# A change to a kernel

A Trainium2 kernel in Tile for eight cores. Each change is traced through the code before it is run; then its result is given, and at the end why.

## The inputs

From the reference program:

~~~python
kernel_name = 'mk_adj_resnorm_d1_adj_r2_1f7e69'
_drawn_inputs = setup_float32
def setup_float32(seed: int=0):
    np.random.seed(seed)
    _w = jnp.asarray
    def _rec_inputs():
        import jax
        import jax.numpy as jnp
        _gk = jax.random.key(0)
        x = -0.0001071 + 1.001 * jax.random.normal(jax.random.fold_in(_gk, 1), (8, 1500, 64), jnp.float32)
        _w = (1.0 + jnp.arange(1500, dtype=jnp.float32)) ** (-0.5)
        _w = _w / _w.mean()
        _pij = jnp.clip(0.0106667 * _w[:, None] * _w[None, :], 0.0, 1.0)
        _a = jax.random.uniform(jax.random.fold_in(_gk, 2), (8, 1500, 1500)) < _pij
        _af = _a.astype(jnp.float32)
        adj = _af
        return (x, adj)
    x, adj = _rec_inputs()
    def _L0_gnn_setup():
        import jax, jax.numpy as jnp
        import numpy as np
        B, N, F = (2, 1500, 64)
        H, OUT, ATT = (4, 16, 16)
        DENSITY = 0.01
        key = jax.random.key(0)
        ks = jax.random.split(key, 6)
        h = jax.random.normal(ks[0], (B, N, F), dtype=jnp.float32)
        a = (jax.random.uniform(ks[1], (B, N, N)) < DENSITY).astype(jnp.float32)
        glorot = lambda k, shape: jax.random.uniform(k, shape, jnp.float32, -1.0, 1.0) * jnp.sqrt(6.0 / (shape[-2] + shape[-1]))
        kernel = glorot(ks[2], (H, F, OUT))
        attention_kernel = glorot(ks[3], (H, F, ATT))
        attention_kernel_2 = glorot(ks[4], (H, F, ATT))
        bias = jax.random.normal(ks[5], (1, 1, H, OUT), dtype=jnp.float32) * 0.01
        return {'h': h, 'a': a, 'kernel': kernel, 'attention_kernel': attention_kernel, 'attention_kernel_2': attention_kernel_2, 'bias': bias}
    _L0_gnn_all = _L0_gnn_setup()
    _L0_gnn_in = {k: v for k, v in _L0_gnn_all.items() if k in ('kernel', 'attention_kernel', 'attention_kernel_2', 'bias')}
    del _L0_gnn_all
    return {'x': x, 'adj': adj, 'L0_gnn_kernel': _L0_gnn_in['kernel'], 'L0_gnn_attention_kernel': _L0_gnn_in['attention_kernel'], 'L0_gnn_attention_kernel_2': _L0_gnn_in['attention_kernel_2'], 'L0_gnn_bias': _L0_gnn_in['bias']}
def setup_float32(seed=0):
    import zlib
    import numpy as np
    out = dict(_drawn_inputs(seed))
    spreads = {}
    factors = {'L0_gnn_bias': 7.56}
    for name, (base, spread) in spreads.items():
        noise = np.random.default_rng([zlib.crc32(name.encode()), seed]).standard_normal(out[name].shape)
        drawn = base * np.exp(spread * noise) if base else spread * noise
        out[name] = jnp.asarray(drawn.astype(out[name].dtype))
    for name, factor in factors.items():
        out[name] = (out[name] * factor).astype(out[name].dtype)
    return out
def setup_inputs():
    return {k: jnp.asarray(v).astype(jnp.bfloat16) for k, v in setup_float32(0).items()}
~~~

## The kernel

This version passes the check below.

~~~python
import concourse.bass as bass
import concourse.tile as tile
from concourse import mybir
F32 = mybir.dt.float32
BF16 = mybir.dt.bfloat16
ACTF = mybir.ActivationFunctionType
OP = mybir.AluOpType
AX = mybir.AxisListType
ET = mybir.EngineType
N = 1500
NT = 12
CH = [(0, 512), (512, 512), (1024, 476)]
MS = [min(128 * t, N - 128) for t in range(NT)]
PSC = 2.0 ** -11
ESC = 0.2 / PSC
def input_shard_spec():
    b = ("core_a", "core_b", "hbm")
    return {"x": (b, None, None), "adj": (b, None, None)}
def _units():
    pats = {
        0: [2, 2, "ft0", 2, 2, "fo1", 2, 2, "ft1", 2, 2, "fo2", 2, 2, "ft2", 2, 2, 2, "fs1", 2, 2, 2, "fs2",
            2, 2, 2, 1, 2, 2, 2, 1, 2],
        1: [2, 2, 1, 2, 2, 2, 1, 2, 2, 2, "T0", 2, 2, 2, 1, 2, 2, 2, 1, 2, 2, 2, 1, 2, 2, 2, 1, 2],
        2: [2, 2, 1, 2, 2, 2, 1, 2, 2, 2, "T1", 2, 2, 2, 1, 2, 2, 2, 1, 2, 2, 2, 1, 2, 2, 2, 1, 2],
    }
    units = []
    for c in range(3):
        heads = [(t, h) for t in range(NT) for h in (0, 2, 1, 3)]
        for it in pats[c]:
            if isinstance(it, int):
                take, heads = heads[:it], heads[it:]
                if take:
                    units.append(("H", c, take))
            elif it[0] == "T":
                units.append(("T", int(it[1])))
            else:
                units.append(("P", it[:2], int(it[2])))
        while heads:
            take, heads = heads[:2], heads[2:]
            units.append(("H", c, take))
    return units
def kernel(tc, ins, outs):
    nc = tc.nc
    x, adj = ins["x"], ins["adj"]
    kern, k1, k2, bias = (ins["L0_gnn_kernel"], ins["L0_gnn_attention_kernel"],
                          ins["L0_gnn_attention_kernel_2"], ins["L0_gnn_bias"])
    out = outs[0]
    with (
        tc.sbuf_pool(name="const", bufs=1) as cp,
        tc.sbuf_pool(name="work", bufs=3) as wp,
        tc.sbuf_pool(name="fin", bufs=2) as fp,
        tc.psum_pool(name="z2", bufs=3) as z2p,
        tc.psum_pool(name="z1", bufs=1) as z1p,
        tc.psum_pool(name="ap", bufs=1) as ap_,
        tc.manual_schedule(engines={ET.PE, ET.Activation, ET.DVE}),
    ):
        xn = cp.tile([128, 3, 4, 64], BF16, name="xn")
        ws = cp.tile([65, 4, 32], BF16, name="ws")
        wo = cp.tile([65, 4, 32], BF16, name="wo")
        wf = cp.tile([65, 4, 32], BF16, name="wf")
        nc.vector.memset(ws[:], 0.0)
        nc.vector.memset(wo[:], 0.0)
        nc.vector.memset(wf[:], 0.0)
        nc.sync.dma_start(out=xn[:, 0:2].rearrange("p c j f -> p c (j f)"),
                          in_=x[0, 0:1024, :].rearrange("(c p j) f -> p c (j f)", c=2, j=4))
        nc.sync.dma_start(out=wo[0:64, :, 0:16], in_=k2[:, :, :].rearrange("h f d -> f h d"))
        nc.sync.dma_start(out=ws[0:64, :, 0:16], in_=k1[:, :, :].rearrange("h f d -> f h d"))
        nc.sync.dma_start(out=xn[0:119, 2], in_=x[0, 1024:1500, :].rearrange("(p j) f -> p j f", j=4))
        nc.gpsimd.dma_start(out=wf[0:64, :, 0:16], in_=kern[:, :, :].rearrange("h f d -> f h d"))
        nc.gpsimd.dma_start(out=wf[64:65, :, 0:16], in_=bias[0, :, :, :])
        at = cp.tile([128, NT, 1504], BF16, name="at")
        atx = cp.tile([128, NT, 16], BF16, name="atx")
        first = [(0, 1), (1, 4), (4, 8), (8, 11)]
        rest = [(0, 4), (4, 8), (8, 11)]
        for ci, (n0, n1) in enumerate(((0, 512), (512, 1024), (1024, 1488))):
            for b0, b1 in (first if ci == 0 else rest):
                nc.sync.dma_start_transpose(out=at[:, b0:b1, n0:n1], in_=adj[0, n0:n1, 128 * b0:128 * b1])
            nc.sync.dma_start_transpose(out=at[:, 11:12, n0:n1], in_=adj[0, n0:n1, N - 128:N])
        nc.sync.dma_start_transpose(out=atx[:, 0:11, :], in_=adj[0, N - 16:N, 0:1408])
        nc.sync.dma_start_transpose(out=atx[:, 11:12, :], in_=adj[0, N - 16:N, N - 128:N])
        warm = cp.tile([128, 512], BF16, name="warm")
        nc.vector.memset(warm[:], 0.0)
        idb = cp.tile([128, 128], BF16, name="idb")
        nc.gpsimd.memset(idb[:], 0.0)
        nc.gpsimd.affine_select(out=idb[:], in_=idb[:], compare_op=OP.not_equal, fill=1.0, base=0,
                                pattern=[[-1, 128]], channel_multiplier=1)
        cc4 = cp.tile([128, 4], F32, name="cc4")
        nc.gpsimd.memset(cc4[:], 0.0)
        nc.gpsimd.affine_select(out=cc4[:], in_=cc4[:], compare_op=OP.not_equal, fill=-1.0625, base=-16,
                                pattern=[[-32, 4]], channel_multiplier=1)
        nc.gpsimd.tensor_copy(at[:, :, 1488:1500], atx[:, :, 4:16])
        ccol = cp.tile([128, 1], F32, name="ccol")
        nc.vector.reduce_sum(ccol[:], cc4[:], axis=AX.X)
        mask = [cp.tile([128, 1], F32, name=f"mask{i}") for i in range(2)]
        for i in range(2):
            for q in range(4):
                nc.vector.memset(mask[i][32 * q:32 * q + 32], 1.0 if q % 2 == i else 0.0)
        eshift = cp.tile([128, 1], F32, name="eshift")
        nc.vector.memset(eshift[:], ESC)
        epsc = cp.tile([128, 1], F32, name="epsc")
        nc.vector.memset(epsc[:], 1e-5)
        mhalf = cp.tile([128, 4], F32, name="mhalf")
        nc.vector.memset(mhalf[:], -0.5)
        nc.vector.memset(wo[64:65, :, 16:17], 1.0)
        nc.vector.memset(wf[64:65, :, 16:17], 1.0)
        xT = [cp.tile([65, 512], BF16, name=f"xT{c}") for c in range(3)]
        for c in range(3):
            nc.vector.memset(xT[c][64:65, :], 1.0)
        tb = cp.tile([65, 128], BF16, name="tb")
        fs1 = [cp.tile([128, 512], BF16, name=f"fs1{c}") for c in range(3)]
        fs2 = [cp.tile([128, 512], BF16, name=f"fs2{c}") for c in range(3)]
        fo = [[cp.tile([128, 512], BF16, name=f"fo{i}{c}") for c in range(3)] for i in range(2)]
        ft = [cp.tile([128, 4, 4, 32], BF16, name=f"ft{c}") for c in range(3)]
        res = [cp.tile([128, 4, 64], BF16, name=f"res{c}") for c in range(3)]
        nc.gpsimd.memset(res[2][:], 0.0)
        tl = cp.tile([128, 1], F32, name="tl")
        nc.scalar.activation(tl[:], epsc[:], ACTF.Exp, scale=-1.0)
        def flat(wt_):
            return wt_[:].rearrange("f h d -> f (h d)")
        wz = z2p.tile([128, 2, 512], F32, name="wz", tag="z2")
        def fill(n):
            for i in range(n):
                nc.tensor.matmul(wz[:, i % 2, :], lhsT=warm[:, 0:128], rhs=warm[:], start=True, stop=True)
        fill(6)
        pta = z1p.tile([64, 2, 128], BF16, name="pta", tag="z1")
        ptb = z2p.tile([64, 2, 128], BF16, name="ptb", tag="z2")
        pt12 = ap_.tile([64, 2, 4, 128], BF16, name="pt12", tag="agg")
        def trx(c, pt, js):
            w4 = CH[c][1] // 4
            for i, j in enumerate(js):
                nc.tensor.transpose(pt[:, i, 0:w4], xn[0:w4, c, j, :], idb[0:w4, 0:w4])
        def evx(eng, c, pt, js):
            w4 = CH[c][1] // 4
            o = xT[c][0:64, 0:4 * w4].rearrange("f (p j) -> f j p", j=4)[:, js[0]:js[-1] + 1]
            eng(o, pt[:, 0:len(js), 0:w4])
        def proj(dst, w_, c):
            w = CH[c][1]
            nc.tensor.matmul(dst[:, 0:w], lhsT=flat(w_), rhs=xT[c][:, 0:w], start=True, stop=True)
        def mkfs2(c):
            w = CH[c][1]
            nc.gpsimd.tensor_scalar(fs2[c][:, 0:w], fs1[c][:, 0:w], 0.25, ccol[:], OP.mult, OP.add)
        trx(0, pta, (0, 1))
        trx(0, ptb, (2, 3))
        trx(1, pt12[:, 0], range(4))
        evx(nc.vector.tensor_copy, 0, pta, (0, 1))
        evx(nc.scalar.copy, 0, ptb, (2, 3))
        pp0 = z2p.tile([128, 512], F32, name="pp0", tag="z2")
        pp1 = z1p.tile([128, 512], F32, name="pp1", tag="z1")
        proj(pp0, ws, 0)
        proj(pp1, wo, 0)
        trx(2, pt12[:, 1], range(4))
        nc.scalar.mul(fs1[0][:], pp0[:], PSC)
        nc.vector.tensor_scalar_mul(fo[0][0][:, 0:128], pp1[:, 0:128], mask[0][:])
        nc.vector.tensor_scalar_mul(fo[1][0][:, 0:128], pp1[:, 0:128], mask[1][:])
        mkfs2(0)
        def late0():
            nc.scalar.activation(fo[0][0][:, 128:512], pp1[:, 128:512], ACTF.Copy, scale=mask[0][:])
            nc.scalar.activation(fo[1][0][:, 128:512], pp1[:, 128:512], ACTF.Copy, scale=mask[1][:])
            evx(nc.scalar.copy, 1, pt12[:, 0], range(4))
            nc.vector.tensor_scalar_mul(tb[64:65, :], wf[64:65].rearrange("f h d -> f (h d)"), 1e-30)
        units = _units()
        U = len(units)
        s1 = [k for k, u in enumerate(units) if u[0] == "H" and len(u[2]) == 1]
        onact = set(s1[:-1])
        st = [dict() for _ in units]
        agg = [None] * 3
        asb = [None] * 3
        pending = []
        def mslice(t):
            if t < 11:
                return t // 4, 128 * (t % 4)
            return 2, MS[11] - 1024
        def emit_S(k):
            u = units[k]
            if u[0] == "H":
                _, c, hs = u
                w = CH[c][1]
                z = (z2p if len(hs) == 2 else z1p).tile([128, len(hs), 512], F32, name="z", tag=f"z{len(hs)}")
                st[k]["z"] = z
                for i, (t, h) in list(enumerate(hs)) * (3 if 1 < k < 14 else 2 if 1 < k < 28 else 1):
                    fc, o = mslice(t)
                    nc.tensor.matmul(z[:, i, 0:w], lhsT=fo[h % 2][fc][64 * (h // 2):64 * (h // 2) + 64, o:o + 128],
                                     rhs=fs1[c][64 * (h // 2):64 * (h // 2) + 64, 0:w], start=True, stop=True)
            elif u[0] == "P":
                z = z1p.tile([128, 512], F32, name="pz", tag="z1")
                st[k]["z"] = z
                if u[1] == "ft":
                    g = u[2]
                    for q in range(4):
                        fc, o = mslice(4 * g + q)
                        nc.tensor.matmul(z[:, 128 * q:128 * q + 128], lhsT=xT[fc][:, o:o + 128], rhs=flat(wf),
                                         start=True, stop=True)
                else:
                    proj(z, wo if u[1] == "fo" else ws, u[2])
            else:
                c = u[1]
                T = z1p.tile([128, 4, 4, 32], BF16, name="T", tag="z1")
                st[k]["z"] = T
                transT(c, T)
        def amask(k):
            _, c, hs = units[k]
            n0, w = CH[c]
            t0, t1 = hs[0][0], hs[-1][0]
            a = at[:, t0:t1 + 1, n0:n0 + w]
            if len(hs) == 2 and t0 == t1:
                a = a.broadcast_to((128, 2, w))
            return a
        def emit_relu(k):
            _, c, hs = units[k]
            w = CH[c][1]
            z = st[k]["z"]
            if k in onact:
                nc.scalar.activation(z[:, :, 0:w], z[:, :, 0:w], ACTF.Relu)
            else:
                nc.vector.scalar_tensor_tensor(z[:, :, 0:w], z[:, :, 0:w], 0.0, amask(k), OP.max, OP.add)
        def emit_S2(k):
            _, c, hs = units[k]
            w = CH[c][1]
            z = st[k]["z"]
            for i, (t, h) in enumerate(hs):
                fc, o = mslice(t)
                nc.tensor.matmul(z[:, i, 0:w], lhsT=fo[h % 2][fc][64 * (h // 2):64 * (h // 2) + 64, o:o + 128],
                                 rhs=fs2[c][64 * (h // 2):64 * (h // 2) + 64, 0:w], start=False, stop=True, skip_group_check=True)
        def emit_exp(k):
            _, c, hs = units[k]
            w = CH[c][1]
            z = st[k]["z"]
            L = len(hs)
            wt = wp.tile([128, L, 512], BF16, name="wt", tag=f"wt{L}", bufs=12 if L == 2 else 5)
            if k in onact:
                w0 = wp.tile([128, L, 512], BF16, name="w0", tag="w0", bufs=2)
                nc.scalar.activation(w0[:, :, 0:w], z[:, :, 0:w], ACTF.Exp, scale=ESC, bias=eshift[:])
                nc.gpsimd.tensor_tensor(wt[:, :, 0:w], w0[:, :, 0:w], amask(k), OP.mult)
            else:
                nc.scalar.activation(wt[:, :, 0:w], z[:, :, 0:w], ACTF.Exp, scale=ESC)
            st[k]["wt"] = wt
            for i, (t, h) in enumerate(hs):
                pending.append((k, c, t, h, wt[:, i, 0:w]))
        def emit_G(item):
            k, c, t, h, wv = item
            w = CH[c][1]
            if agg[c] is None:
                agg[c] = ap_.tile([128, 512], F32, name="agg", tag="agg")
                nc.tensor.matmul(agg[c][:, 0:w], lhsT=tb[64:65, :], rhs=xT[c][64:65, 0:w], start=True, stop=False,
                                 skip_group_check=True)
            if t == 11:
                lhsT = ft[2][:, 3, h, :]
            else:
                lhsT = ft[t // 4][:, t % 4, h, :]
            nc.tensor.matmul(agg[c][32 * h:32 * h + 32, 0:w], lhsT=lhsT, rhs=wv, start=False,
                             stop=(t == NT - 1), skip_group_check=True)
        def emit_asb(c):
            w = CH[c][1]
            asb[c] = fp.tile([128, 512], BF16, name="asb")
            nc.vector.tensor_copy(asb[c][:, 0:w], agg[c][:, 0:w])
        def transT(c, T):
            n0, w = CH[c]
            for j in range(4):
                nc.tensor.transpose(T[0:w // 4, j].rearrange("p h d -> p (h d)"),
                                    asb[c][:, 0:w].rearrange("q (p j) -> q j p", j=4)[:, j, :], idb[:])
        fin = {}
        def fin_start(c, T):
            P = CH[c][1] // 4
            f = fin[c] = dict(T=T, P=P)
            f["rc"] = fp.tile([128, 16, 1], F32, name="rc")
            f["y"] = fp.tile([128, 4, 64], F32, name="y")
            f["bs"] = fp.tile([128, 4, 6], F32, name="bs")
            f["mv"] = fp.tile([128, 4, 2], F32, name="mv")
            f["rs"] = fp.tile([128, 4], F32, name="rs")
        def fin_rc(c):
            f = fin[c]
            P = f["P"]
            f["Tm"] = f["T"][0:P].rearrange("p j h d -> p (j h) d")
            nc.vector.reciprocal(f["rc"][0:P], f["Tm"][:, :, 16:17])
        def fin_y(c, eng):
            f = fin[c]
            P, y = f["P"], f["y"]
            yv = y[0:P].rearrange("p j (h d) -> p (j h) d", h=4)
            nc.vector.scalar_tensor_tensor(yv, f["Tm"][:, :, 0:16], 0.0, f["rc"][0:P].broadcast_to((P, 16, 16)),
                                           OP.max, OP.mult)
            eng.tensor_tensor(y[0:P], y[0:P], xn[0:P, c], OP.add)
        def fin_stats(c):
            f = fin[c]
            P = f["P"]
            for j in range(4):
                nc.vector.bn_stats(f["bs"][0:P, j], f["y"][0:P, j])
            for j in range(4):
                nc.vector.bn_aggr(f["mv"][0:P, j], f["bs"][0:P, j])
        def fin_out(c, eng):
            f = fin[c]
            P, y, mv, rs = f["P"], f["y"], f["mv"], f["rs"]
            if c < 2:
                nc.gpsimd.tensor_tensor(rs[0:P], mv[0:P, :, 1], epsc[0:P].broadcast_to((P, 4)), OP.add)
                nc.gpsimd.tensor_tensor(rs[0:P], rs[0:P], mhalf[0:P], OP.pow)
            else:
                nc.scalar.activation(rs[0:P], mv[0:P, :, 1], ACTF.Sqrt, bias=epsc[0:P])
            eng.tensor_tensor(y[0:P], y[0:P], mv[0:P, :, 0:1].broadcast_to((P, 4, 64)), OP.subtract)
            if c == 2:
                nc.vector.reciprocal(rs[0:P], rs[0:P])
            eng.tensor_tensor(res[c][0:P], y[0:P], rs[0:P].rearrange("p (j o) -> p j o", o=1).broadcast_to((P, 4, 64)),
                              OP.mult)
        every = [cp.tile([128, 8, 256], BF16, name=f"every{c}") for c in range(3)]
        def exchange(c):
            n0, w = CH[c]
            with tc.collective(replica_groups=[list(range(8))], shared_outs=[every[c][:]], sems=1) as cc:
                (recv,) = cc.sems
                inc = cc.remote_dma_broadcast_einops(every[c][:], res[c][:].rearrange("p j d -> p (j d)"),
                                                     remote_sem=recv, repeat="R p f -> S p R f")
                cc.wait_inc(recv, inc, acquire=[every[c][:]])
            nc.sync.dma_start(out=out[:, n0:n0 + w, :].rearrange("b (p j) d -> p b (j d)", j=4),
                              in_=every[c][0:w // 4])
        last = {c: max(k for k, u in enumerate(units) if u[0] == "H" and u[1] == c) for c in range(3)}
        flushed = -1
        stage = {}
        heldS = []
        def is_z1(k):
            return units[k][0] != "H" or len(units[k][2]) == 1
        def is_act(k):
            return 0 <= k < U and k in onact
        emit_S(0)
        emit_S(1)
        emit_S(2)
        late0()
        for k in range(U + 6):
            kind = units[k][0] if k < U else None
            if kind == "H" and k not in onact:
                emit_relu(k)
            if k in stage:
                stage[k]()
            for c in range(3):
                if flushed >= c and asb[c] is None:
                    if k >= last[c] + 4:
                        emit_asb(c)
            if kind == "H":
                if not is_act(k):
                    emit_S2(k)
                    emit_exp(k)
            elif kind == "P":
                _, what, c = units[k]
                z = st[k]["z"]
                if what == "ft":
                    nc.scalar.copy(ft[c][:].rearrange("p t h d -> p (t h d)"), z[:])
                    if c == 0:
                        evx(nc.vector.tensor_copy, 2, pt12[:, 1], range(4))
                    if c == 2:
                        nc.gpsimd.memset(ft[2][0:36, 3], 0.0)
                else:
                    w = CH[c][1]
                    if what == "fo":
                        nc.scalar.activation(fo[0][c][:, 0:w], z[:, 0:w], ACTF.Copy, scale=mask[0][:])
                        nc.scalar.activation(fo[1][c][:, 0:w], z[:, 0:w], ACTF.Copy, scale=mask[1][:])
                    else:
                        nc.scalar.mul(fs1[c][:, 0:w], z[:, 0:w], PSC)
                        mkfs2(c)
            elif kind == "T":
                c = units[k][1]
                fin_start(c, st[k]["z"])
                fin_rc(c)
                stage[k + 1] = lambda c=c: fin_y(c, nc.gpsimd)
                stage[k + 3] = lambda c=c: fin_stats(c)
                stage[k + 4] = lambda c=c: (fin_out(c, nc.gpsimd), exchange(c))
            if is_act(k + 1):
                emit_relu(k + 1)
            while heldS:
                emit_S(heldS.pop())
            if is_act(k - 1):
                emit_S2(k - 1)
                emit_exp(k - 1)
            if k == last[2]:
                nc.scalar.activation(tl[:], eshift[:], ACTF.Sqrt)
            if k + 3 < U and not is_z1(k + 3):
                if is_act(k):
                    heldS.append(k + 3)
                else:
                    emit_S(k + 3)
            if 2 < k + 2 < U and is_z1(k + 2):
                emit_S(k + 2)
            def ready(it):
                lag = 3 if it[0] in onact else 2
                c = it[1]
                return it[0] + lag <= k and (c == 0 or asb[c - 1] is not None)
            if k + 1 >= U or is_z1(k + 1) or any(last[c] + 3 <= k <= last[c] + 4 for c in range(3)):
                while pending and ready(pending[0]):
                    c = pending[0][1]
                    emit_G(pending.pop(0))
                    if not any(it[1] == c for it in pending) and k >= last[c] + 2:
                        flushed = c
        if asb[2] is None:
            emit_asb(2)
        T = z1p.tile([128, 4, 4, 32], BF16, name="T", tag="z1")
        transT(2, T)
        fin_start(2, T)
        fin_rc(2)
        fin_y(2, nc.vector)
        fin_stats(2)
        fin_out(2, nc.vector)
        exchange(2)
~~~

## The check

Each version is built for the chip and then run in the instruction-level simulator with its race detector on. The run must end, and the outputs must be finite and agree with the reference within bounds. A version can fail by a data race, a semaphore race, a deadlock, NaN or inf, wrong values, a read of memory that it has not written, or a refusal by the build. The simulator fills memory that was never written with NaN and refuses most reads of bytes that still belong to an earlier tile. Tile gives a tile its slot at its first write; tiles of one tag take their slots in the order in which the code first writes them, while other ready work may be reordered; a deadlock over slots is found when the kernel is built.

## Change 1, to the kernel above

~~~diff
--- before.py
+++ after.py
@@ -9,7 +9,9 @@
 ET = mybir.EngineType
 N = 1500
 NT = 12
-CH = [(0, 512), (512, 512), (1024, 476)]
+CH = [(0, 464, 4), (464, 464, 4), (928, 444, 4), (1372, 128, 1)]
+NC_ = len(CH)
+MCH = [(0, 512), (512, 512), (1024, 476)]
 MS = [min(128 * t, N - 128) for t in range(NT)]
 PSC = 2.0 ** -11
 ESC = 0.2 / PSC
@@ -18,26 +20,25 @@
     return {"x": (b, None, None), "adj": (b, None, None)}
 def _units():
     pats = {
-        0: [2, 2, "ft0", 2, 2, "fo1", 2, 2, "ft1", 2, 2, "fo2", 2, 2, "ft2", 2, 2, 2, "fs1", 2, 2, 2, "fs2",
-            2, 2, 2, 1, 2, 2, 2, 1, 2],
-        1: [2, 2, 1, 2, 2, 2, 1, 2, 2, 2, "T0", 2, 2, 2, 1, 2, 2, 2, 1, 2, 2, 2, 1, 2, 2, 2, 1, 2],
-        2: [2, 2, 1, 2, 2, 2, 1, 2, 2, 2, "T1", 2, 2, 2, 1, 2, 2, 2, 1, 2, 2, 2, 1, 2, 2, 2, 1, 2],
+        0: [2, 2, "ft0", 2, 2, "fo1", 2, 2, "ft1", 2, 2, "x3", 2, 2, "fo2", 2, 2, "ft2", 2, 2, "fs1", 2, 2, 2, "fs2",
+            2, 2, 2, "fs3", 2, 2, 2, 2],
+        1: [1, 2, 2, 2, 1, 2, 2, 2, "T0", 2, 2, 2, 1, 2, 2, 2, 1, 2, 2, 2, 1, 2, 2, 2, 1, 2, 2, 2],
+        2: [1, 2, 2, 2, 1, 2, 2, 2, "T1", 2, 2, 2, 1, 2, 2, 2, 1, 2, 2, 2, 1, 2, 2, 2, 1, 2, 2, 2],
+        3: [8, 8, 8, 8, "T2", 8, 8],
     }
     units = []
-    for c in range(3):
+    for c in range(NC_):
         heads = [(t, h) for t in range(NT) for h in (0, 2, 1, 3)]
         for it in pats[c]:
             if isinstance(it, int):
                 take, heads = heads[:it], heads[it:]
-                if take:
-                    units.append(("H", c, take))
+                assert len(take) == it, (c, it)
+                units.append(("H", c, take))
             elif it[0] == "T":
                 units.append(("T", int(it[1])))
             else:
-                units.append(("P", it[:2], int(it[2])))
-        while heads:
-            take, heads = heads[:2], heads[2:]
-            units.append(("H", c, take))
+                units.append(("P", it[:-1], int(it[-1])))
+        assert not heads, (c, len(heads))
     return units
 def kernel(tc, ins, outs):
     nc = tc.nc
@@ -54,25 +55,28 @@
         tc.psum_pool(name="ap", bufs=1) as ap_,
         tc.manual_schedule(engines={ET.PE, ET.Activation, ET.DVE}),
     ):
-        xn = cp.tile([128, 3, 4, 64], BF16, name="xn")
+        xa = cp.tile([128, 3, 4, 64], BF16, name="xa")
+        x3 = cp.tile([128, 1, 64], BF16, name="x3")
+        xn = [xa[:, 0], xa[:, 1], xa[:, 2], x3[:]]
         ws = cp.tile([65, 4, 32], BF16, name="ws")
         wo = cp.tile([65, 4, 32], BF16, name="wo")
         wf = cp.tile([65, 4, 32], BF16, name="wf")
         nc.vector.memset(ws[:], 0.0)
         nc.vector.memset(wo[:], 0.0)
         nc.vector.memset(wf[:], 0.0)
-        nc.sync.dma_start(out=xn[:, 0:2].rearrange("p c j f -> p c (j f)"),
-                          in_=x[0, 0:1024, :].rearrange("(c p j) f -> p c (j f)", c=2, j=4))
+        nc.sync.dma_start(out=xa[0:116, 0:2].rearrange("p c j f -> p c (j f)"),
+                          in_=x[0, 0:928, :].rearrange("(c p j) f -> p c (j f)", c=2, j=4))
         nc.sync.dma_start(out=wo[0:64, :, 0:16], in_=k2[:, :, :].rearrange("h f d -> f h d"))
         nc.sync.dma_start(out=ws[0:64, :, 0:16], in_=k1[:, :, :].rearrange("h f d -> f h d"))
-        nc.sync.dma_start(out=xn[0:119, 2], in_=x[0, 1024:1500, :].rearrange("(p j) f -> p j f", j=4))
+        nc.sync.dma_start(out=xa[0:111, 2], in_=x[0, 928:1372, :].rearrange("(p j) f -> p j f", j=4))
+        nc.gpsimd.dma_start(out=x3[:, 0], in_=x[0, 1372:1500, :])
         nc.gpsimd.dma_start(out=wf[0:64, :, 0:16], in_=kern[:, :, :].rearrange("h f d -> f h d"))
         nc.gpsimd.dma_start(out=wf[64:65, :, 0:16], in_=bias[0, :, :, :])
         at = cp.tile([128, NT, 1504], BF16, name="at")
         atx = cp.tile([128, NT, 16], BF16, name="atx")
         first = [(0, 1), (1, 4), (4, 8), (8, 11)]
         rest = [(0, 4), (4, 8), (8, 11)]
-        for ci, (n0, n1) in enumerate(((0, 512), (512, 1024), (1024, 1488))):
+        for ci, (n0, n1) in enumerate(((0, 464), (464, 928), (928, 1376), (1376, 1488))):
             for b0, b1 in (first if ci == 0 else rest):
                 nc.sync.dma_start_transpose(out=at[:, b0:b1, n0:n1], in_=adj[0, n0:n1, 128 * b0:128 * b1])
             nc.sync.dma_start_transpose(out=at[:, 11:12, n0:n1], in_=adj[0, n0:n1, N - 128:N])
@@ -103,16 +107,18 @@
         nc.vector.memset(mhalf[:], -0.5)
         nc.vector.memset(wo[64:65, :, 16:17], 1.0)
         nc.vector.memset(wf[64:65, :, 16:17], 1.0)
-        xT = [cp.tile([65, 512], BF16, name=f"xT{c}") for c in range(3)]
-        for c in range(3):
-            nc.vector.memset(xT[c][64:65, :], 1.0)
+        xT = cp.tile([65, N], BF16, name="xT")
+        for n0, w in ((0, 464), (464, 560), (1024, 476)):
+            nc.vector.memset(xT[64:65, n0:n0 + w], 1.0)
         tb = cp.tile([65, 128], BF16, name="tb")
-        fs1 = [cp.tile([128, 512], BF16, name=f"fs1{c}") for c in range(3)]
-        fs2 = [cp.tile([128, 512], BF16, name=f"fs2{c}") for c in range(3)]
+        fs1 = [cp.tile([128, 512], BF16, name=f"fs1{c}") for c in range(NC_)]
+        fs2 = [cp.tile([128, 512], BF16, name=f"fs2{c}") for c in range(NC_)]
         fo = [[cp.tile([128, 512], BF16, name=f"fo{i}{c}") for c in range(3)] for i in range(2)]
         ft = [cp.tile([128, 4, 4, 32], BF16, name=f"ft{c}") for c in range(3)]
-        res = [cp.tile([128, 4, 64], BF16, name=f"res{c}") for c in range(3)]
-        nc.gpsimd.memset(res[2][:], 0.0)
+        res = [cp.tile([128, CH[c][2], 64], BF16, name=f"res{c}") for c in range(NC_)]
+        for c in range(3):
+            nc.gpsimd.memset(res[c][96:128], 0.0)
+        fox = [cp.tile([128, 512], BF16, name=f"fox{c}") for c in range(3)]
         tl = cp.tile([128, 1], F32, name="tl")
         nc.scalar.activation(tl[:], epsc[:], ACTF.Exp, scale=-1.0)
         def flat(wt_):
@@ -126,16 +132,15 @@
         ptb = z2p.tile([64, 2, 128], BF16, name="ptb", tag="z2")
         pt12 = ap_.tile([64, 2, 4, 128], BF16, name="pt12", tag="agg")
         def trx(c, pt, js):
-            w4 = CH[c][1] // 4
+            P = CH[c][1] // CH[c][2]
             for i, j in enumerate(js):
-                nc.tensor.transpose(pt[:, i, 0:w4], xn[0:w4, c, j, :], idb[0:w4, 0:w4])
+                nc.tensor.transpose(pt[:, i, 0:P], xn[c][0:P, j, :], idb[0:P, 0:P])
         def evx(eng, c, pt, js):
-            w4 = CH[c][1] // 4
-            o = xT[c][0:64, 0:4 * w4].rearrange("f (p j) -> f j p", j=4)[:, js[0]:js[-1] + 1]
-            eng(o, pt[:, 0:len(js), 0:w4])
-        def proj(dst, w_, c):
-            w = CH[c][1]
-            nc.tensor.matmul(dst[:, 0:w], lhsT=flat(w_), rhs=xT[c][:, 0:w], start=True, stop=True)
+            n0, w, J = CH[c]
+            o = xT[0:64, n0:n0 + w].rearrange("f (p j) -> f j p", j=J)[:, js[0]:js[-1] + 1]
+            eng(o, pt[:, 0:len(js), 0:w // J])
+        def proj(dst, w_, n0, w):
+            nc.tensor.matmul(dst[:, 0:w], lhsT=flat(w_), rhs=xT[:, n0:n0 + w], start=True, stop=True)
         def mkfs2(c):
             w = CH[c][1]
             nc.gpsimd.tensor_scalar(fs2[c][:, 0:w], fs1[c][:, 0:w], 0.25, ccol[:], OP.mult, OP.add)
@@ -146,60 +151,71 @@
         evx(nc.scalar.copy, 0, ptb, (2, 3))
         pp0 = z2p.tile([128, 512], F32, name="pp0", tag="z2")
         pp1 = z1p.tile([128, 512], F32, name="pp1", tag="z1")
-        proj(pp0, ws, 0)
-        proj(pp1, wo, 0)
+        proj(pp0, ws, 0, 464)
+        proj(pp1, wo, 0, 384)
         trx(2, pt12[:, 1], range(4))
-        nc.scalar.mul(fs1[0][:], pp0[:], PSC)
+        nc.scalar.mul(fs1[0][:, 0:464], pp0[:, 0:464], PSC)
         nc.vector.tensor_scalar_mul(fo[0][0][:, 0:128], pp1[:, 0:128], mask[0][:])
         nc.vector.tensor_scalar_mul(fo[1][0][:, 0:128], pp1[:, 0:128], mask[1][:])
         mkfs2(0)
         def late0():
+            evx(nc.scalar.copy, 1, pt12[:, 0], range(4))
+            proj(pp1[:, 384:512], wo, 384, 128)
             nc.scalar.activation(fo[0][0][:, 128:512], pp1[:, 128:512], ACTF.Copy, scale=mask[0][:])
             nc.scalar.activation(fo[1][0][:, 128:512], pp1[:, 128:512], ACTF.Copy, scale=mask[1][:])
-            evx(nc.scalar.copy, 1, pt12[:, 0], range(4))
             nc.vector.tensor_scalar_mul(tb[64:65, :], wf[64:65].rearrange("f h d -> f (h d)"), 1e-30)
         units = _units()
         U = len(units)
         s1 = [k for k, u in enumerate(units) if u[0] == "H" and len(u[2]) == 1]
-        onact = set(s1[:-1])
+        onact = set(s1)
         st = [dict() for _ in units]
-        agg = [None] * 3
-        asb = [None] * 3
+        agg = [None] * NC_
+        asb = [None] * NC_
         pending = []
         def mslice(t):
             if t < 11:
                 return t // 4, 128 * (t % 4)
             return 2, MS[11] - 1024
+        def zt(L):
+            if L == 8:
+                return z2p.tile([128, 8, 128], F32, name="z", tag="z2")
+            return (z2p if L == 2 else z1p).tile([128, L, 512], F32, name="z", tag=f"z{L}")
         def emit_S(k):
             u = units[k]
             if u[0] == "H":
                 _, c, hs = u
                 w = CH[c][1]
-                z = (z2p if len(hs) == 2 else z1p).tile([128, len(hs), 512], F32, name="z", tag=f"z{len(hs)}")
+                z = zt(len(hs))
                 st[k]["z"] = z
-                for i, (t, h) in list(enumerate(hs)) * (3 if 1 < k < 14 else 2 if 1 < k < 28 else 1):
+                for i, (t, h) in list(enumerate(hs)) * (3 if 1 < k < 6 else 2 if 1 < k < 12 else 1):
                     fc, o = mslice(t)
                     nc.tensor.matmul(z[:, i, 0:w], lhsT=fo[h % 2][fc][64 * (h // 2):64 * (h // 2) + 64, o:o + 128],
                                      rhs=fs1[c][64 * (h // 2):64 * (h // 2) + 64, 0:w], start=True, stop=True)
             elif u[0] == "P":
-                z = z1p.tile([128, 512], F32, name="pz", tag="z1")
-                st[k]["z"] = z
+                if u[1] != "x":
+                    z = z1p.tile([128, 512], F32, name="pz", tag="z1")
+                    st[k]["z"] = z
                 if u[1] == "ft":
                     g = u[2]
                     for q in range(4):
-                        fc, o = mslice(4 * g + q)
-                        nc.tensor.matmul(z[:, 128 * q:128 * q + 128], lhsT=xT[fc][:, o:o + 128], rhs=flat(wf),
+                        m0 = MS[4 * g + q]
+                        nc.tensor.matmul(z[:, 128 * q:128 * q + 128], lhsT=xT[:, m0:m0 + 128], rhs=flat(wf),
                                          start=True, stop=True)
+                elif u[1] == "x":
+                    z = st[k]["z"] = z1p.tile([64, 1, 128], BF16, name="pt3", tag="z1")
+                    trx(3, z, (0,))
+                elif u[1] == "fo":
+                    proj(z, wo, *MCH[u[2]])
                 else:
-                    proj(z, wo if u[1] == "fo" else ws, u[2])
+                    proj(z, ws, *CH[u[2]][:2])
             else:
                 c = u[1]
-                T = z1p.tile([128, 4, 4, 32], BF16, name="T", tag="z1")
+                T = z1p.tile([128, CH[c][2], 4, 32], BF16, name="T", tag="z1")
                 st[k]["z"] = T
                 transT(c, T)
         def amask(k):
             _, c, hs = units[k]
-            n0, w = CH[c]
+            n0, w, _ = CH[c]
             t0, t1 = hs[0][0], hs[-1][0]
             a = at[:, t0:t1 + 1, n0:n0 + w]
             if len(hs) == 2 and t0 == t1:
@@ -212,7 +228,14 @@
             if k in onact:
                 nc.scalar.activation(z[:, :, 0:w], z[:, :, 0:w], ACTF.Relu)
             else:
-                nc.vector.scalar_tensor_tensor(z[:, :, 0:w], z[:, :, 0:w], 0.0, amask(k), OP.max, OP.add)
+                L = len(hs)
+                if L == 8:
+                    parts = [(z[:, 4 * i:4 * i + 4], at[:, hs[4 * i][0]:hs[4 * i][0] + 1, CH[c][0]:CH[c][0] + w]
+                              .broadcast_to((128, 4, w))) for i in range(2)]
+                else:
+                    parts = [(z[:, :, 0:w], amask(k))]
+                for zv, am in parts:
+                    nc.vector.scalar_tensor_tensor(zv, zv, 0.0, am, OP.max, OP.add)
         def emit_S2(k):
             _, c, hs = units[k]
             w = CH[c][1]
@@ -226,7 +249,7 @@
             w = CH[c][1]
             z = st[k]["z"]
             L = len(hs)
-            wt = wp.tile([128, L, 512], BF16, name="wt", tag=f"wt{L}", bufs=12 if L == 2 else 5)
+            wt = wp.tile([128, L, w if L == 8 else 512], BF16, name="wt", tag=f"wt{L}", bufs={1: 5, 2: 12, 8: 6}[L])
             if k in onact:
                 w0 = wp.tile([128, L, 512], BF16, name="w0", tag="w0", bufs=2)
                 nc.scalar.activation(w0[:, :, 0:w], z[:, :, 0:w], ACTF.Exp, scale=ESC, bias=eshift[:])
@@ -241,7 +264,7 @@
             w = CH[c][1]
             if agg[c] is None:
                 agg[c] = ap_.tile([128, 512], F32, name="agg", tag="agg")
-                nc.tensor.matmul(agg[c][:, 0:w], lhsT=tb[64:65, :], rhs=xT[c][64:65, 0:w], start=True, stop=False,
+                nc.tensor.matmul(agg[c][:, 0:w], lhsT=tb[64:65, :], rhs=xT[64:65, CH[c][0]:CH[c][0] + w], start=True, stop=False,
                                  skip_group_check=True)
             if t == 11:
                 lhsT = ft[2][:, 3, h, :]
@@ -252,21 +275,21 @@
         def emit_asb(c):
             w = CH[c][1]
             asb[c] = fp.tile([128, 512], BF16, name="asb")
-            nc.vector.tensor_copy(asb[c][:, 0:w], agg[c][:, 0:w])
+            (nc.vector.tensor_copy if c == 3 else nc.scalar.copy)(asb[c][:, 0:w], agg[c][:, 0:w])
         def transT(c, T):
-            n0, w = CH[c]
-            for j in range(4):
-                nc.tensor.transpose(T[0:w // 4, j].rearrange("p h d -> p (h d)"),
-                                    asb[c][:, 0:w].rearrange("q (p j) -> q j p", j=4)[:, j, :], idb[:])
+            n0, w, J = CH[c]
+            for j in range(J):
+                nc.tensor.transpose(T[0:w // J, j].rearrange("p h d -> p (h d)"),
+                                    asb[c][:, 0:w].rearrange("q (p j) -> q j p", j=J)[:, j, :], idb[:])
         fin = {}
         def fin_start(c, T):
-            P = CH[c][1] // 4
-            f = fin[c] = dict(T=T, P=P)
-            f["rc"] = fp.tile([128, 16, 1], F32, name="rc")
-            f["y"] = fp.tile([128, 4, 64], F32, name="y")
-            f["bs"] = fp.tile([128, 4, 6], F32, name="bs")
-            f["mv"] = fp.tile([128, 4, 2], F32, name="mv")
-            f["rs"] = fp.tile([128, 4], F32, name="rs")
+            P, J = CH[c][1] // CH[c][2], CH[c][2]
+            f = fin[c] = dict(T=T, P=P, J=J)
+            f["rc"] = fp.tile([128, 4 * J, 1], F32, name="rc")
+            f["y"] = fp.tile([128, J, 64], F32, name="y")
+            f["bs"] = fp.tile([128, J, 6], F32, name="bs")
+            f["mv"] = fp.tile([128, J, 2], F32, name="mv")
+            f["rs"] = fp.tile([128, J], F32, name="rs")
         def fin_rc(c):
             f = fin[c]
             P = f["P"]
@@ -274,42 +297,42 @@
             nc.vector.reciprocal(f["rc"][0:P], f["Tm"][:, :, 16:17])
         def fin_y(c, eng):
             f = fin[c]
-            P, y = f["P"], f["y"]
+            P, y, J = f["P"], f["y"], f["J"]
             yv = y[0:P].rearrange("p j (h d) -> p (j h) d", h=4)
-            nc.vector.scalar_tensor_tensor(yv, f["Tm"][:, :, 0:16], 0.0, f["rc"][0:P].broadcast_to((P, 16, 16)),
+            nc.vector.scalar_tensor_tensor(yv, f["Tm"][:, :, 0:16], 0.0, f["rc"][0:P].broadcast_to((P, 4 * J, 16)),
                                            OP.max, OP.mult)
-            eng.tensor_tensor(y[0:P], y[0:P], xn[0:P, c], OP.add)
+            eng.tensor_tensor(y[0:P], y[0:P], xn[c][0:P], OP.add)
         def fin_stats(c):
             f = fin[c]
             P = f["P"]
-            for j in range(4):
+            for j in range(f["J"]):
                 nc.vector.bn_stats(f["bs"][0:P, j], f["y"][0:P, j])
-            for j in range(4):
+            for j in range(f["J"]):
                 nc.vector.bn_aggr(f["mv"][0:P, j], f["bs"][0:P, j])
         def fin_out(c, eng):
             f = fin[c]
-            P, y, mv, rs = f["P"], f["y"], f["mv"], f["rs"]
-            if c < 2:
-                nc.gpsimd.tensor_tensor(rs[0:P], mv[0:P, :, 1], epsc[0:P].broadcast_to((P, 4)), OP.add)
+            P, y, mv, rs, J = f["P"], f["y"], f["mv"], f["rs"], f["J"]
+            if c < 3:
+                nc.gpsimd.tensor_tensor(rs[0:P], mv[0:P, :, 1], epsc[0:P].broadcast_to((P, J)), OP.add)
                 nc.gpsimd.tensor_tensor(rs[0:P], rs[0:P], mhalf[0:P], OP.pow)
+                eng.tensor_tensor(y[0:P], y[0:P], mv[0:P, :, 0:1].broadcast_to((P, J, 64)), OP.subtract)
+                eng.tensor_tensor(res[c][0:P], y[0:P],
+                                  rs[0:P].rearrange("p (j o) -> p j o", o=1).broadcast_to((P, J, 64)), OP.mult)
             else:
                 nc.scalar.activation(rs[0:P], mv[0:P, :, 1], ACTF.Sqrt, bias=epsc[0:P])
-            eng.tensor_tensor(y[0:P], y[0:P], mv[0:P, :, 0:1].broadcast_to((P, 4, 64)), OP.subtract)
-            if c == 2:
                 nc.vector.reciprocal(rs[0:P], rs[0:P])
-            eng.tensor_tensor(res[c][0:P], y[0:P], rs[0:P].rearrange("p (j o) -> p j o", o=1).broadcast_to((P, 4, 64)),
-                              OP.mult)
-        every = [cp.tile([128, 8, 256], BF16, name=f"every{c}") for c in range(3)]
+                nc.vector.tensor_scalar(res[c][0:P, 0], y[0:P, 0], mv[0:P, 0, 0:1], rs[0:P], OP.subtract, OP.mult)
+        every = [cp.tile([128, 8, 64 * CH[c][2]], BF16, name=f"every{c}") for c in range(NC_)]
         def exchange(c):
-            n0, w = CH[c]
+            n0, w, J = CH[c]
             with tc.collective(replica_groups=[list(range(8))], shared_outs=[every[c][:]], sems=1) as cc:
                 (recv,) = cc.sems
                 inc = cc.remote_dma_broadcast_einops(every[c][:], res[c][:].rearrange("p j d -> p (j d)"),
                                                      remote_sem=recv, repeat="R p f -> S p R f")
                 cc.wait_inc(recv, inc, acquire=[every[c][:]])
-            nc.sync.dma_start(out=out[:, n0:n0 + w, :].rearrange("b (p j) d -> p b (j d)", j=4),
-                              in_=every[c][0:w // 4])
-        last = {c: max(k for k, u in enumerate(units) if u[0] == "H" and u[1] == c) for c in range(3)}
+            nc.sync.dma_start(out=out[:, n0:n0 + w, :].rearrange("b (p j) d -> p b (j d)", j=J),
+                              in_=every[c][0:w // J])
+        last = {c: max(k for k, u in enumerate(units) if u[0] == "H" and u[1] == c) for c in range(NC_)}
         flushed = -1
         stage = {}
         heldS = []
@@ -319,18 +342,14 @@
             return 0 <= k < U and k in onact
         emit_S(0)
         emit_S(1)
+        late0()
         emit_S(2)
-        late0()
         for k in range(U + 6):
             kind = units[k][0] if k < U else None
             if kind == "H" and k not in onact:
                 emit_relu(k)
             if k in stage:
                 stage[k]()
-            for c in range(3):
-                if flushed >= c and asb[c] is None:
-                    if k >= last[c] + 4:
-                        emit_asb(c)
             if kind == "H":
                 if not is_act(k):
                     emit_S2(k)
@@ -338,18 +357,22 @@
             elif kind == "P":
                 _, what, c = units[k]
                 z = st[k]["z"]
-                if what == "ft":
+                if what == "x":
+                    evx(nc.scalar.copy, 3, z, (0,))
+                elif what == "ft":
                     nc.scalar.copy(ft[c][:].rearrange("p t h d -> p (t h d)"), z[:])
                     if c == 0:
                         evx(nc.vector.tensor_copy, 2, pt12[:, 1], range(4))
                     if c == 2:
                         nc.gpsimd.memset(ft[2][0:36, 3], 0.0)
                 else:
-                    w = CH[c][1]
                     if what == "fo":
-                        nc.scalar.activation(fo[0][c][:, 0:w], z[:, 0:w], ACTF.Copy, scale=mask[0][:])
-                        nc.scalar.activation(fo[1][c][:, 0:w], z[:, 0:w], ACTF.Copy, scale=mask[1][:])
+                        w = MCH[c][1]
+                        nc.scalar.copy(fox[c][:, 0:w], z[:, 0:w])
+                        for i in range(2):
+                            nc.gpsimd.tensor_scalar(fo[i][c][:, 0:w], fox[c][:, 0:w], mask[i][:], None, OP.mult)
                     else:
+                        w = CH[c][1]
                         nc.scalar.mul(fs1[c][:, 0:w], z[:, 0:w], PSC)
                         mkfs2(c)
             elif kind == "T":
@@ -366,7 +389,10 @@
             if is_act(k - 1):
                 emit_S2(k - 1)
                 emit_exp(k - 1)
-            if k == last[2]:
+            for c in range(NC_):
+                if flushed >= c and asb[c] is None and k >= last[c] + 3:
+                    emit_asb(c)
+            if k == last[3]:
                 nc.scalar.activation(tl[:], eshift[:], ACTF.Sqrt)
             if k + 3 < U and not is_z1(k + 3):
                 if is_act(k):
@@ -379,19 +405,19 @@
                 lag = 3 if it[0] in onact else 2
                 c = it[1]
                 return it[0] + lag <= k and (c == 0 or asb[c - 1] is not None)
-            if k + 1 >= U or is_z1(k + 1) or any(last[c] + 3 <= k <= last[c] + 4 for c in range(3)):
+            if k + 1 >= U or is_z1(k + 1) or any(last[c] + 2 <= k <= last[c] + 3 for c in range(NC_)):
                 while pending and ready(pending[0]):
                     c = pending[0][1]
                     emit_G(pending.pop(0))
                     if not any(it[1] == c for it in pending) and k >= last[c] + 2:
                         flushed = c
-        if asb[2] is None:
-            emit_asb(2)
-        T = z1p.tile([128, 4, 4, 32], BF16, name="T", tag="z1")
-        transT(2, T)
-        fin_start(2, T)
-        fin_rc(2)
-        fin_y(2, nc.vector)
-        fin_stats(2)
-        fin_out(2, nc.vector)
-        exchange(2)
+        if asb[3] is None:
+            emit_asb(3)
+        T = z1p.tile([128, 1, 4, 32], BF16, name="T", tag="z1")
+        transT(3, T)
+        fin_start(3, T)
+        fin_rc(3)
+        fin_y(3, nc.vector)
+        fin_stats(3)
+        fin_out(3, nc.vector)
+        exchange(3)
~~~

### Trace

1. The diff, hunk by hunk.
 - `CH` becomes four chunks (464, 464, 444, 128) with J of 4, 4, 4, 1. `MCH` keeps the old node chunks for `fo`.
 - `_units` has new patterns and asserts. Chunk 3 uses 8-head units.
 - x loads split into `xa` and `x3`. Adjacency transposes split at 464, 928, 1376, 1488.
 - `xT` becomes one [65, 1500] tile. `fs1`/`fs2` number four. `res` is sized by J, with memsets of rows 96:128. `fox` is new.
 - `proj(pp1, wo, 0, 384)`, and `late0` projects the last 128 columns and now runs before `emit_S(2)`.
 - `zt(8)` uses tag z2; `wt8` is new; relu is in two parts; asb moves to ScalarE and later in the trip; the final stage is c=3.

2. Unit counts: each of chunks 0 to 2 must hold 48 heads. Pattern 0: 2,2 | 2,2 | 2,2 | 2,2 | 2,2 | 2,2 | 2,2 | 2,2,2 | 2,2,2 | 2,2,2,2. The twos before "fs1" are seven pairs, 14 units; then 3, 3, 4 give 24 units, 48 heads. Pattern 1: 1,2,2,2,1,2,2,2 = 14; then five blocks: 2,2,2,1 = 7, four times = 28, then 2,2,2 = 6. Total 48. Pattern 2 is the same. Pattern 3: 6 x 8 = 48. The asserts hold.

3. Heads and mask. With order (0,2,1,3) and a leading 1, pattern 1 takes unit (0,0), then (0,2),(0,1), then (0,3),(1,0), crossing t. `amask` gives t0:t1+1 = 2 tiles, matching two heads. After the second 1, parity returns. For L=8, hs[0] and hs[4] each start a t: `z[:, 4*i:4*i+4]` is [128,4,128], and the mask broadcasts [128,1,128] to four. These agree.

4. PSUM space. z2: 3 bufs of [128,2,512] F32, 4096 bytes, two banks each = 6. The eight-head tile is 8*128*4 = 4096 bytes. z1: one bank, agg: one bank. Eight in total. Head i at 512*i bytes: i 0 to 3 in bank 0, 4 to 7 in bank 1. No matmul crosses a bank.

5. has_written in the eight-head units. `emit_S` issues start=True for each of the four heads in one bank; each clears the bank's bits and sets only its own columns. The Trainium skill's PSUM page states that `first_mm` clears bits over the whole 2 KiB bank × quadrants written. After heads 0 to 3, only head 3's 128 columns have bits set in bank 0. Then VectorE relu+mask writes data and leaves bits alone. Then `emit_S2` uses start=False on heads 0..3.
 - Head 0: columns 0:128 have bits clear, so the matmul overwrites. The relu term and the mask are lost; z becomes 0.25·s − 1.0625 type terms alone.
 - Heads 1 and 2: the same. Head 3: accumulates properly. In bank 1 heads 4 to 6 are lost, head 7 correct.
 
 Is the repetition of any help? `k` for chunk 3 is above 12, so it is 1, and repetition in order would end with the same clear anyway.

6. Does the two-head case escape? There w is 464 and each head has its own bank, i at 2048*i bytes, so one `start=True` per bank. Accumulation holds. The fault belongs to L=8 only.

7. Size of that fault. Score in PSUM is PSC-scaled, and the mask 1.0 added gives ESC·1 = 409.6 against the −1.0625 row, whose contribution is about −1 times the sum column (`wo[64,:,16]=1`, `ccol` −1.0625 at row 32h+16). With mask lost, z ≈ 0.25·PSC·s − 1.0625·1. The exponent is ESC·z ≈ 0.05·s − 435, so exp gives 0 for every neighbour. `fs1` row 16 is 0 since `ws` keeps column 16 at 0, so fs2 is −1.0625 there. In the proper case 1 − 1.0625 = −0.0625 gives exponent −25.6 plus the scores, which is finite. With the mask lost, all weights of heads 0, 2, 1 (positions 0 to 2) underflow to 0.
 The aggregate of those heads is then only the `tb` seed: wf row 64 times 1e-30, with the sum column 1e-30. T[...,16] = 1e-30 after bf16, reciprocal 1e30, value bias·1e-30·1e30 = bias. This is the isolated-node path, and it is finite. So nodes 1372 to 1499 get relu(bias) for three heads of four. Finite and wrong.

8. Are other faults met first? `fox` read by gpsimd: `fo` chunk 2 writes 0:476, reads 0:476 from `fox`. `tensor_scalar` with a per-partition fp32 mask on SBUF is legal; no PSUM operand.
 - `pt3` [64,1,128] with P=128, `xn[3][0:128, 0, :]` is fine; `x3` is loaded from 1372:1500.
 - `xT` order: "ft0" (unit index 2) reads columns 0:512; 0:464 is written by evx 0 and 464:928 by `late0`, issued before `emit_S(2)`. "fo1" (index 5) needs 512:1024; chunk 2's evx at k=2 writes 928:1372, and `emit_S(5)` comes at trip 3. "ft1" needs up to 1024, present. x3's evx is at index 11. "fo2" is index 14, S at trip 12, after trip 11. "ft2" follows; both see 1372:1500.
 - `pp1` second projection: columns 384:512 with start=True clear bits only; data of 0:384 stays. The VectorE reads of 0:128 precede by tracked same-bank order.

9. Adjacency columns: 464:928, 928:1376 and 1376:1488 are 16-multiples; 1488:1500 comes from `atx`. For chunk 3, 1372:1500 is covered. `res[c][96:128]` is memset before 0:116 or 0:111 is overwritten, so the broadcast reads written rows; `res[3]` has P=128, full.

10. Masks of fo timing and T units: "T0" in pattern 1 follows 8 H units (S at T−2). With base b and last[0] = b−1, T0 is at b+8, S at trip b+6; asb needs k ≥ last+3 = b+2 and `flushed`. The flush opens at last+2..last+3, or a z1 neighbour. At k = b+1, lag 2 makes item b−1 ready, so all of chunk 0 drains and asb(0) comes at b+2. "T2" in pattern 3 has 4 units before: T2 at b+4, S at b+2, at the end of trip b+2; asb(2) at trip b+2, after flush at b+1, is emitted before that S. `transT(2)` thus finds `asb[2]`. The wt8 ring: pending units of chunk 3 wait at most a few trips, six bufs for six units, no lock. wt2's 12 bufs: the longest two-head run without z1 is short of that, including the four ending chunk 0.

11. SBUF. Added: `wt8` 6×2048 = 12,288 bytes, `fox` 3,072, fs1/fs2 2,048, smaller `every`/`res` items near 0.6 KB. `at` is 36,096, wt2 24,576, wt1 5,120; the total stays far below 208 KiB.

12. Weighing. Building, ordering and coverage close in the lines above. The certain fault is step 5: four `start=True` groups in one bank followed by `start=False` accumulation. It occurs on every schedule, because TensorE writes land in issue order, and the simulator follows the written-bits. Three heads of every four in chunk 3 lose relu and mask, and step 7 shows finite results. `skip_group_check=True` on S2 leaves the group check silent. The forecast is finite wrong values in nodes 1372 to 1499.

Verdict before the run: it gives wrong values (chance of passing: 6 in 100).

### Result

The version failed with a data race.

~~~text
concourse.bass_interp.WorkerRaceCondition: Worker process crashed during simulation: 1 (exit code 1), 2 (exit code 1), 3 (exit code 1), 4 (exit code 1), 6 (exit code 1), 7 (exit code 1), 8 (exit code 1)
Worker 1 raised bass_rust.PsumBankConflict: PSUM bank conflict (core 0): PE WRITE(z_1137) and the earlier PE WRITE(z_1137) both use PSUM bank 0, partitions 0-31, and nothing orders them: the earlier instruction is PE instruction #968 and engine PE is only synchronized with PE instructions through #960. PSUM collision: two Tensor Engine matmuls from different row tiles (stationary operands at SBUF partitions 0 and 64, tiling mode 64x128) write the same PSUM bank quadrant (partitions 0-127 and 0-127) without ordering. The PE array runs different row tiles of one tiling mode concurrently; on trn2 [cut]
Prior Instruction I-1138 :  PE Matmult wait:S[Activation_88]>=104 out=[dt.float32@z_1137_set:[[1024, 128], [1, 128]]] in=[dt.bfloat16@fs13_191_set:[[512, 64], [1, 128]], dt.bfloat16@fo00_196_set:[[512, 64], [1, 128]]] start_tensor_calc=True stop_tensor_calc=True tile_size=(64, 128) tile_position=(0, 0) ldweights=False  layer=timed_kernel
Current Instruction I-1139 :  PE Matmult out=[dt.float32@z_1137_set+128:[[1024, 128], [1, 128]]] in=[dt.bfloat16@fs13_191_set+32768:[[512, 64], [1, 128]], dt.bfloat16@fo00_196_set+32768:[[512, 64], [1, 128]]] start_tensor_calc=True stop_tensor_calc=True tile_size=(64, 128) tile_position=(64, 0) ldweights=False  layer=timed_kernel
Prior Instruction Traceback:
File "kernel.py", line 401, in kernel
emit_S(k + 3)
File "kernel.py", line 192, in emit_S
nc.tensor.matmul(z[:, i, 0:w], lhsT=fo[h % 2][fc][64 * (h // 2):64 * (h // 2) + 64, o:o + 128],
~~~

## Trying a fix

The message names two PE writes to `z_1137` in bank 0: I-1138 from row tile (0, 0), and I-1139, 128 elements further, from (64, 0); the middle of its text is cut. `pats[3]` takes eight heads in order 0, 2, 1, 3, and `zt(8)` gives each 128 columns, so four share a bank. `64 * (h // 2)` puts heads 0 and 1 on row tile 0 and heads 2 and 3 on 64. Queue order does not separate row tiles. `emit_S2` repeats the mix. Step 5's lost written-bits remain behind it. This repair is to give each bank one row tile and one `start=True` before all its accumulations. Regrouping chunk 3's heads keeps the eight-head units; masks must follow that order, and a full-bank zero write can open each bank.

~~~diff
--- before.py
+++ after.py
@@ -30,4 +30,6 @@
     for c in range(NC_):
         heads = [(t, h) for t in range(NT) for h in (0, 2, 1, 3)]
+        if c == 3:
+            heads = [(t + d, 2 * r + b) for t in range(0, NT, 2) for r in (0, 1) for d in (0, 1) for b in (0, 1)]
         for it in pats[c]:
             if isinstance(it, int):
@@ -188,8 +190,14 @@
                 z = zt(len(hs))
                 st[k]["z"] = z
+                if len(hs) == 8:
+                    for b in range(2):
+                        nc.tensor.matmul(z[:, 4 * b:4 * b + 4].rearrange("p h n -> p (h n)"),
+                                         lhsT=warm[64 * b:64 * b + 64, 0:128], rhs=warm[64 * b:64 * b + 64, :],
+                                         start=True, stop=False, skip_group_check=True)
                 for i, (t, h) in list(enumerate(hs)) * (3 if 1 < k < 6 else 2 if 1 < k < 12 else 1):
                     fc, o = mslice(t)
                     nc.tensor.matmul(z[:, i, 0:w], lhsT=fo[h % 2][fc][64 * (h // 2):64 * (h // 2) + 64, o:o + 128],
-                                     rhs=fs1[c][64 * (h // 2):64 * (h // 2) + 64, 0:w], start=True, stop=True)
+                                     rhs=fs1[c][64 * (h // 2):64 * (h // 2) + 64, 0:w], start=len(hs) != 8, stop=True,
+                                     skip_group_check=len(hs) == 8)
             elif u[0] == "P":
                 if u[1] != "x":
@@ -231,6 +239,6 @@
                 L = len(hs)
                 if L == 8:
-                    parts = [(z[:, 4 * i:4 * i + 4], at[:, hs[4 * i][0]:hs[4 * i][0] + 1, CH[c][0]:CH[c][0] + w]
-                              .broadcast_to((128, 4, w))) for i in range(2)]
+                    parts = [(z[:, 2 * i:2 * i + 2], at[:, hs[2 * i][0]:hs[2 * i][0] + 1, CH[c][0]:CH[c][0] + w]
+                              .broadcast_to((128, 2, w))) for i in range(4)]
                 else:
                     parts = [(z[:, :, 0:w], amask(k))]
~~~

Slots 0 to 3 now hold heads 0 and 1 of two blocks, slots 4 to 7 heads 2 and 3, so each bank sees one row tile in `emit_S` and `emit_S2`. The zero write sets all 512 columns' bits, and later writes add. Four mask pairs follow the new order; aggregation still takes every block and head once. No space is added. The remaining risks are the changed head order and a fault in the final chunk not yet simulated, such as in its exchange. Chance of passing: 82 in 100.

The patched version passed the check.

The run confirms that the patched version passes the check in the simulator; it was not run on a chip. The patch cures the collision, and keeps the four chunks and eight-head units. It costs two full-bank zero matmuls per eight-head unit, 12 in all, and four mask parts in place of two. By the written-bits rule, `start=True` on each bank's first head would do without the zero writes. One row tile per bank is this repair's choice and not the only one: the rule also allows two row tiles in a bank when their writes are ordered so that they never overlap in time. No run tested the regrouping alone.

## Why change 1 failed

The deciding rule is on the Trainium skill's PSUM page: different row tiles may not write one bank × quadrant at the same time, and software has to keep them apart. In the kernel before the change each head had `512` F32 columns, a whole bank, so the alternating row tiles of one unit never met in one.

A chip would be harmed. The same page measured error 1004 at four or more fp32 columns per matmul; here there are 128.

The trace in hindsight. Step 4 went wrong. It did the right arithmetic, "i 0 to 3 in bank 0, 4 to 7 in bank 1", then tested only whether a matmul crosses a bank. It never set the bank beside `64 * (h // 2)` and the order `(0, 2, 1, 3)`, both printed. Step 12 then took ordering as closed and relied on "TensorE writes land in issue order"; issue order does not keep matmuls from different row tiles from writing at the same time.

Step 5's fault is real by the written-bits rule, though no run showed it alone: four `start=True` in one bank leave bits only on the last head's columns. The patched version lacks it, because each bank is opened by one zero write and its heads use `start=len(hs) != 8`. It would come after the collision, which happens in the first matmuls of the first such unit.

The ordering found in step 10 agrees with the code. Step 11 miscounts the added `every` and `res` items as "near 0.6 KB": the fourth `every` tile takes 8·64·2 = 1,024 bytes per partition and the fourth `res` tile 128, so 1,152 bytes, which does not change its conclusion. Two smaller slips change nothing either: step 1 moves every `asb` copy to ScalarE, while the copy for `c == 3` stays on VectorE, and step 6 gives `w` as 464 for all two-head units, while chunk 2 has 444.

To carry over. When a change packs several matmul outputs into one PSUM bank, list for each its row tile (the operands' start partition) and its tiling mode beside its bank, and check that unordered matmuls from different row tiles of one tiling mode never share a bank quadrant. Then check which `start=True` clears the bits of groups still to be accumulated.
